# A change to a kernel

A Trainium2 kernel in raw Bass. Each change is traced through the code before it is run; then its result is given, and at the end why.

## The inputs

From the reference program:

~~~python
kernel_name = 'mk_seq_postln_d1_jaxref_r8_ed8a14'
~~~

The reference program's inputs, by name, type and shape:

~~~text
L0_attn_hidden_states: float32 [2, 1024, 512]
L0_attn_Wq: float32 [4096, 512]
L0_attn_Wk: float32 [1024, 512]
L0_attn_Wv: float32 [1024, 512]
L0_attn_Wo: float32 [512, 4096]
L0_ffn_W_base: float32 [512, 512]
L0_ffn_b_base: float32 [512]
L0_ffn_W_router: float32 [8, 512]
L0_ffn_b_router: float32 [8]
L0_ffn_lora_A: float32 [8, 512, 16]
L0_ffn_lora_B: float32 [8, 16, 512]
~~~

## The kernel

This version passes the check below. Parts that the changes do not touch are left out, as marked.

~~~python
from contextlib import ExitStack
import concourse.bass as bass
from concourse import mybir
from concourse.alu_op_type import AluOpType as ALU
ACT = mybir.ActivationFunctionType
AX = mybir.AxisListType
F32 = mybir.dt.float32
F32R = mybir.dt.float32r
BF16 = mybir.dt.bfloat16
P = 128
HEADS_PER_KV = 4
EPS = 1e-5
# ... lines 13 to 25 left out
def attention_ffn(nc, xT, x, wqT, wkvT, woT, loraB, b_base, b_router, cosT, sinT, ranks, out):
    B, S, E = x.shape
    KV = woT.shape[0]
    H = HEADS_PER_KV
    D = wkvT.shape[2] // 2
    C = E // P
    T = S // P
    TV = T - 1
    KEYS = TV * P
    R = loraB.shape[0]
    NEXP = b_router.shape[0]
    RANK = R // NEXP
    HP = H * P
# ... lines 39 to 41 left out
    with ctx:
        def sb(name, shape, dt=F32):
            return ctx.enter_context(nc.sbuf_tensor(name, shape, dt))
        def sem(name):
            return ctx.enter_context(nc.semaphore(name))
        x_hi = sb("x_hi", [P, C, S], F32R)
        x_lo = sb("x_lo", [P, C, S], F32R)
# ... lines 49 to 51 left out
        k_next = sb("k_next", [P, S])
# ... lines 53 to 57 left out
        q_lo = sb("q_lo", [P, 2, H, 2 * P], F32R)
# ... lines 59 to 61 left out
        oT_hi = sb("oT_hi", [P, HP], F32R)
        oT_lo = sb("oT_lo", [P, HP], F32R)
        wq_hi = sb("wq_hi", [P, C, HP], F32R)
        wq_lo = sb("wq_lo", [P, C, HP], F32R)
        wkv_hi = sb("wkv_hi", [P, C, 2 * D], F32R)
        wkv_lo = sb("wkv_lo", [P, C, 2 * D], F32R)
        wo_hi = sb("wo_hi", [P, H, E], F32R)
        wo_lo = sb("wo_lo", [P, H, E], F32R)
        lb_hi = sb("lb_hi", [P, E], F32R)
        lb_lo = sb("lb_lo", [P, E], F32R)
        stage = [sb(f"stage{i}", [P, 2 * HP]) for i in range(2)]
        rope_a = sb("rope_a", [P, 2 * 2 * P])
        rope_s = sb("rope_s", [P, 2 * 2 * P])
# ... lines 75 to 83 left out
        h_sb = sb("h_sb", [P, T, R + NEXP])
        bb = sb("bb", [P, E])
        small = sb("small", [P, 3 * T + 2 * NEXP + 4])
        stats = sb("stats", [P, T, 6])
        mv = sb("mv", [P, T, 2])
# ... lines 89 to 93 left out
        z = sb("z", [P, T, NEXP])
        zs = sb("zs", [P, T, NEXP])
        zc = sb("zc", [P, T, NEXP])
        zk = sb("zk", [P, T, NEXP])
        zt = sb("zt", [P, T, NEXP])
        wts = sb("wts", [P, T, NEXP])
        kz, tau, rk = (small[:, i * T:(i + 1) * T] for i in range(3))
        br = small[:, 3 * T:3 * T + NEXP]
        rank = small[:, 3 * T + NEXP:3 * T + 2 * NEXP]
        eps = small[:, 3 * T + 2 * NEXP:3 * T + 2 * NEXP + 1]
        ps_s = ctx.enter_context(nc.psum_tensor("ps_s", [P, 2, 1024], F32))
# ... lines 105 to 113 stand in the diff
        stage_in = [sem("stage_in0"), sem("stage_in1")]
        stage1_free = sem("stage1_free")
        wkv_split, wq_split, wo_split = sem("wkv_split"), sem("wq_split"), sem("wo_split")
        lb_split = sem("lb_split")
        w_hi_done = sem("w_hi_done")
        xh_done = sem("xh_done")
        xl_done = sem("xl_done")
        proj_ready = sem("proj_ready")
        half_swapped = sem("half_swapped")
        rope_cos, rope_swapped, rope_sin, rope_sum = (sem("rope_cos"), sem("rope_swapped"), sem("rope_sin"), sem("rope_sum"))
        q_hi_done, q_split = sem("q_hi_done"), sem("q_split")
        k_hi_done, k_split = sem("k_hi_done"), sem("k_split")
        v_proj, vT_copied, v_turned, v_copied = sem("v_proj"), sem("vT_copied"), sem("v_turned"), sem("v_copied")
# ... lines 127 to 135 left out
        pT_hi_done, pT_split = sem("pT_hi_done"), sem("pT_split")
        o_ready = sem("o_ready")
        oT_hi_done, oT_split = sem("oT_hi_done"), sem("oT_split")
# ... lines 139 to 144 stand in the diff
        f_biased = sem("f_biased")
        f_gated, f_gT, f_gT_hi, f_gT_lo = sem("f_gated"), sem("f_gT"), sem("f_gT_hi"), sem("f_gT_lo")
        f_out, f_sum, f_stat2, f_std2, f_rstd2, f_done = (sem("f_out"), sem("f_sum"), sem("f_stat2"), sem("f_std2"), sem("f_rstd2"), sem("f_done"))
        stored = sem("stored")
        def rope_slot(g, what, last):
            order = []
            for gg in range(T):
                if not last or gg <= 4:
                    order.append((gg, "q"))
                if not last and gg in (1, 2):
# ... lines 155 to 160 stand in the diff
        def counts(eng, b, kv):
            n = b * KV + kv
            held = {k: eng.snap(n * k) for k in (1, 2, 5, 8, 10, T * H, T * TV)}
            held["nb"] = eng.snap(n + b)
            def after(dn):
                def at(k, c):
                    return held[k] + ((dn if k == "nb" else dn * k) + c)
                return at
            return after
        def wait_apart(eng, s, count):
            eng.wait_ge(s, count)
            eng.sem_inc(waits_passed, 1)
        def tiles_of_batch(eng, b, tile):
            after = counts(eng, b, 0)
            tile(0, after(0), last=False, first=True)
            with eng.Fori(0, KV - 1) as kv:
                after = counts(eng, b, kv)
# ... lines 178 to 180 left out
            after = counts(eng, b, KV - 1)
# ... lines 182 to 186 left out
        def _(sp):
            sp.dma_start(cos_sb[:], cosT).then_inc(consts_in, 16)
            sp.dma_start(sin_sb[:], sinT).then_inc(consts_in, 16)
            sp.dma_start(rank, ranks.rearrange("(a n) -> a n", a=1).broadcast_to([P, NEXP])).then_inc(consts_in, 16)
            sp.dma_start(br, b_router.rearrange("(a n) -> a n", a=1).broadcast_to([P, NEXP])).then_inc(consts_in, 16)
            sp.dma_start(bb[:], b_base.rearrange("(a n) -> a n", a=1).broadcast_to([P, E])).then_inc(consts_in, 16)
            def load(i, src):
# ... lines 194 to 208 stand in the diff
                    sp.wait_ge(wq_split, nb + 1)
                    load(0, of_group(wkvT, kv + 1))
                    sp.wait_ge(stage1_free, n2b + 1)
                    load(1, of_group(woT, kv)[:, 0:2])
                    sp.wait_ge(wkv_split, nb + 2)
                    load(0, of_group(woT, kv)[:, 2:4])
                    sp.wait_ge(stage1_free, n2b + 2)
                    load(1, of_group(wqT, kv + 1)[:, 0:2])
                    sp.wait_ge(wo_split, b * KV + kv + 1)
# ... lines 218 to 228 stand in the diff
            nc.gpsimd.memset(mask_mid[:], 0.0).then_inc(built, 1)
            nc.gpsimd.memset(mask_end[:], 0.0).then_inc(built, 1)
            nc.gpsimd.memset(eps, EPS).then_inc(built, 1)
            pool.wait_ge(built, 4)
            nc.gpsimd.affine_select(out=ident[:], in_=ident[:], compare_op=ALU.not_equal, fill=1.0, base=0,
                                    pattern=[[-1, P]], channel_multiplier=1).then_inc(built, 1)
            for m, end in ((mask_mid, KEYS), (mask_end, KEYS + P)):
                nc.gpsimd.affine_select(out=m[:, 0:P], in_=m[:, 0:P], compare_op=ALU.is_ge, fill=MASKED, base=0,
                                        pattern=[[1, P]], channel_multiplier=-1).then_inc(built, 1)
                nc.gpsimd.affine_select(out=m[:, end - P:end], in_=m[:, end - P:end], compare_op=ALU.is_ge,
                                        fill=MASKED, base=0, pattern=[[-1, P]],
                                        channel_multiplier=1).then_inc(built, 1)
            def split(i, loaded, hi, lo, width, hi_count):
                wait_apart(pool, stage_in[i], loaded)
                src = stage[i][:, 0:width]
                nc.gpsimd.tensor_scalar(hi, src, 1.0, 1.0, ALU.mult, ALU.mult).then_inc(w_hi_done, 1)
                pool.wait_ge(w_hi_done, hi_count)
                return nc.gpsimd.tensor_tensor(lo, src, hi.bitcast(F32), ALU.subtract)
            def chunks(t, a=0, z_=C):
                return t[:, a:z_].rearrange("p c n -> p (c n)")
            def norm(at, dn, j, h):
# ... lines 250 to 260 stand in the diff
                split(0, in0 + 16, chunks(wkv_hi), chunks(wkv_lo), 2 * HP, hi0 + 1).then_inc(wkv_split, 1)
                split(1, in1 + 16, chunks(wq_hi, 0, 2), chunks(wq_lo, 0, 2), 2 * HP, hi0 + 2)\
                    .then_inc(stage1_free, 1)
                split(0, in0 + 32, chunks(wq_hi, 2, 4), chunks(wq_lo, 2, 4), 2 * HP, hi0 + 3)\
# ... lines 265 to 275 stand in the diff
                def tile(g, at, last, first=False):
                    dn, j = following(g)
                    if g == 0:
                        pool.wait_ge(v_proj, at(2, 2))
                        split(0, at(2, 0) * 16 + at(1, 0) * 16 + b2_16 + 16 * 3, chunks(wkv_hi), chunks(wkv_lo),
                              2 * HP, at(5, 4) + b4).then_inc(wkv_split, 1)
                    if not last and g in (2, 3):
                        times_sin(at, rope_slot(g - 1, "k", last), (g - 2) * 512, 512, 1)
                    if not (last and g == T - 1):
                        for h in range(H):
                            norm(at, dn, j, h)
                    if not last or g <= 4:
                        times_sin(at, rope_slot(g, "q", last), ((g + 3) // 2) % 4 * 2 * P, 2 * P, 2)
# ... lines 289 to 295 left out
                    if g == 4:
                        pool.wait_ge(proj_ready, at(10, rope_slot(4, "q", last) + 1))
                        split(1, at(2, 3) * 16 + b2_16, chunks(wq_hi, 0, 2), chunks(wq_lo, 0, 2), 2 * HP,
                              at(5, 7) + b4).then_inc(stage1_free, 1)
                        split(0, at(2, 0) * 16 + at(1, 0) * 16 + b2_16 + 16 * 5, chunks(wq_hi, 2, 4),
                              chunks(wq_lo, 2, 4), 2 * HP, at(5, 8) + b4).then_inc(wq_split, 1)
                tiles_of_batch(pool, b, tile)
                split(1, (b + 1) * (16 * (2 * KV + 2)), lb_hi[:], lb_lo[:], E, (b + 1) * (5 * KV + 4))\
                    .then_inc(lb_split, 1)
# ... lines 305 to 311 stand in the diff
                nc.tensor.matmul(out_, a_hi, b_hi, start=first, stop=False)
                nc.tensor.matmul(out_, a_hi, b_lo, start=False, stop=False)
                return nc.tensor.matmul(out_, a_lo, b_hi, start=False, stop=last)
            def project_q(bank, pair, half):
                t0 = pair * 2 * P
                for hh in range(2):
                    h = 2 * half + hh
                    for c in range(C):
                        mm = three(bank[:, hh * 2 * P:(hh + 1) * 2 * P], wq_hi[:, c, h * P:(h + 1) * P],
                                   wq_lo[:, c, h * P:(h + 1) * P], x_hi[:, c, t0:t0 + 2 * P],
                                   x_lo[:, c, t0:t0 + 2 * P], c == 0, c == C - 1)
                mm.then_inc(proj_ready, 1)
            def project_kv(bank, which, half):
                w, t0 = which * D, half * 512
                for c in range(C):
                    mm = three(bank, wkv_hi[:, c, w:w + D], wkv_lo[:, c, w:w + D], x_hi[:, c, t0:t0 + 512],
                               x_lo[:, c, t0:t0 + 512], c == 0, c == C - 1)
                mm.then_inc(v_proj if which else proj_ready, 1)
            def turn_v(bank):
                for k in range(4):
                    mm = nc.tensor.transpose(bank[:, k * P:(k + 1) * P], vT[:, k * P:(k + 1) * P], ident[:])
                mm.then_inc(v_turned, 1)
            def scores(at, dn, j, h, fresh=False):
                if j % 2 == 0 and h % 2 == 0:
                    pe.wait_ge(q_split, at(8, dn * 8 + j + h // 2 + 1))
                if not (fresh and h < 2):
                    pe.wait_ge(masked, at(T * H, dn * T * H + j * H + h - 1))
                slot, off = h % 2, (j % 2) * P
                for part, (col, kb, cnt) in enumerate(score_chunks(j, T)[1]):
                    if h == 0 and j == 0:
                        pe.wait_ge(k_split, at(2, 2 * dn + part + 1))
                    mm = three(ps_s[:, slot, col:col + cnt * P],
                               q_hi[:, (j // 2) % 2, h, off:off + P], q_lo[:, (j // 2) % 2, h, off:off + P],
                               k_hi[:, kb * P:(kb + cnt) * P], k_lo[:, kb * P:(kb + cnt) * P], True, True)
                mm.then_inc(s_ready, 1)
            def turn_p(at, g, t):
                if t == 0:
                    pe.wait_ge(normed, at(T * H, (g + 1) * H))
                k = g * TV + t
                pe.wait_ge(pT_split, at(T * TV, k - 1 + CREDIT))
                for h in range(H):
                    mm = nc.tensor.transpose(ps_t[:, k % 2, h * P:(h + 1) * P], p[:, g % 2, h, t * P:(t + 1) * P],
                                             ident[:])
                mm.then_inc(pT_ready, 1)
            def times_v(at, g, t, first=False):
# ... lines 357 to 361 left out
                pe.wait_ge(pT_split, at(T * TV, k + 1 + CREDIT))
                mm = three(ps_o[:], v_hi[:, j, :], v_lo[:, j, :], pT_hi[:, k % 2, :], pT_lo[:, k % 2, :],
                           t == 0, t == TV - 1)
                if t == TV - 1:
                    mm.then_inc(o_ready, 1)
                elif g == T - 1 and t == 3:
                    mm.then_inc(v_used, 1)
            def times_wo(at, g):
# ... lines 370 to 372 left out
                for h in range(H):
                    mm = three(ps_m[:], oT_hi[:, h * P:(h + 1) * P], oT_lo[:, h * P:(h + 1) * P],
                               wo_hi[:, h, :], wo_lo[:, h, :], h == 0, h == H - 1)
                mm.then_inc(wo_ready, 1)
            def projections_read(at, g, last):
                if g == 0:
                    pe.wait_ge(rope_swapped, at(10, 5))
                elif last and g >= 6:
                    pe.wait_ge(y_added, at(8, g - 1))
                elif not last and g in (2, 3):
                    pe.wait_ge(rope_swapped, at(10, rope_slot(g - 1, "k", last) + 1))
# ... lines 384 to 387 left out
                else:
                    pe.wait_ge(rope_swapped, at(10, rope_slot(g - 1, "q", last) + 1))
            def tile(g, at, last, first=False):
# ... lines 391 to 410 left out
                if not last or g <= 4:
                    if g == 5:
                        pe.wait_ge(wq_split, at("nb", 2))
                    if not first:
                        pe.wait_ge(y_added, at(8, g))
                    project_q(ps_m[:], ((g + 3) // 2) % 4, (g + 1) % 2)
# ... lines 417 to 421 left out
                if not last and 1 <= g <= 6:
                    pe.wait_ge(rope_swapped, at(10, rope_slot(g, "q", last) + 1))
                    if g == 1:
                        pe.wait_ge(wkv_split, at("nb", 2))
                    if g in (1, 2):
                        project_kv(ps_m[:], 0, g - 1)
                    elif g in (3, 5):
                        project_kv(ps_m[:], 1, (g - 3) // 2)
                    else:
                        pe.wait_ge(vT_copied, at(2, 3 if g == 4 else 4))
                        turn_v(ps_m[:])
                times_v(at, g, 6)
# ... lines 434 to 460 stand in the diff
                times_wo(atL, 0)
                def turn_y(i):
                    pe.wait_ge(f_norm, b * T + i + 1)
                    if i == 0:
                        pe.wait_ge(pT_split, atL(T * TV, CREDIT))
                    if i >= 2:
                        pe.wait_ge(f_lo, b * T + i - 1)
                    for c in range(C):
                        mm = nc.tensor.transpose(ps_t[:, i % 2, c * P:(c + 1) * P], y[:, i, c * P:(c + 1) * P],
                                                 ident[:])
                    mm.then_inc(f_turned, 1)
                def down(i):
                    pe.wait_ge(f_lo, b * T + i + 1)
                    if i == 0:
                        pe.wait_ge(wkv_split, (b + 1) * (KV + 1))
                        pe.wait_ge(y_added, atL(8, 0))
                    if i >= 2:
                        pe.wait_ge(f_copied, b * T + i - 1)
                    bank = (ps_m, ps_o)[i % 2]
                    for c in range(C):
                        mm = three(bank[:, 0:2 * D], x_hi[:, c, i * P:(i + 1) * P], x_lo[:, c, i * P:(i + 1) * P],
                                   wkv_hi[:, c, :], wkv_lo[:, c, :], c == 0, c == C - 1)
                    mm.then_inc(f_h, 1)
# ... lines 484 to 486 left out
                    down(i)
                    if i + 2 < T:
                        turn_y(i + 2)
# ... lines 490 to 499 stand in the diff
                    if i < 2:
                        pe.wait_ge(f_lo, b * T + T)
                    else:
                        pe.wait_ge(f_gT_lo, b * T + i - 1)
                    nc.tensor.transpose(ps_t[:, i % 2, 0:P], gated[:, i % 2, :], ident[:]).then_inc(f_gT, 1)
                def up(i):
                    pe.wait_ge(f_gT_lo, b * T + i + 1)
# ... lines 507 to 535 stand in the diff
                    nc.scalar.copy(k_hi[:, 0:K_CUT], k_next[:, 0:K_CUT]).then_inc(k_hi_done, 1)
                else:
                    nc.scalar.copy(k_hi[:, K_CUT:S], k_next[:, K_CUT:S])
                    nc.scalar.copy(k_hi[:, S:S + P], k_next[:, 0:P]).then_inc(k_hi_done, 1)
            def v_high(half):
                nc.scalar.copy(v_hi[:, 4 * half:4 * half + 4, :], v_next[:, 4 * half:4 * half + 4, :])\
                    .then_inc(v_hi_done, 1)
            def copy_vT(at, dn, half, bank):
                act.wait_ge(v_proj, at(2, 2 * dn + half + 1))
                if dn or half:
                    act.wait_ge(v_turned, at(2, 2 * dn + half))
                nc.scalar.copy(vT[:], bank).then_inc(vT_copied, 1)
            def copy_v(at, dn, half, bank):
# ... lines 549 to 551 left out
                nc.scalar.copy(v_next[:, 4 * half:4 * half + 4, :].rearrange("p k d -> p (k d)"), bank)\
                    .then_inc(v_copied, 1)
            def exp(at, dn, j, h):
                act.wait_ge(negated, at(T * H, dn * T * H + j * H + h + 1))
                nc.scalar.activation(p[:, j % 2, h, :], p[:, j % 2, h, :], ACT.Exp, bias=neg_max[:, j % 2, h:h + 1],
                                     scale=SCALE, accum_out=row_sum[:, j % 2, h:h + 1]).then_inc(exp_done, 1)
            def p_high(at, g, t):
                k = g * TV + t
                act.wait_ge(pT_ready, at(T * TV, k + 1))
                nc.scalar.copy(pT_hi[:, k % 2, :], ps_t[:, k % 2, :]).then_inc(pT_hi_done, 1)
            def tile(g, at, last, first=False):
# ... lines 563 to 589 left out
                if not last:
                    if g == 6:
                        act.wait_ge(s_ready, at(T * H, T * H))
# ... lines 593 to 599 left out
                nc.scalar.copy(oT_hi[:], ps_o[:]).then_inc(oT_hi_done, 1)
# ... lines 601 to 603 left out
            with act.Fori(0, B) as b:
                at0 = counts(act, b, 0)(0)
                for c in range(C):
                    act.wait_ge(xt_in[c], b * 16 + 16)
# ... lines 608 to 630 stand in the diff
                def h_copy(i):
                    act.wait_ge(f_h, b * T + i + 1)
                    nc.scalar.copy(h_sb[:, i, :], (ps_m, ps_o)[i % 2][:, 0:R + NEXP]).then_inc(f_copied, 1)
                for i in range(T):
                    act.wait_ge(f_turned, b * T + i + 1)
                    nc.scalar.copy(x_hi[:, :, i * P:(i + 1) * P],
                                   ps_t[:, i % 2, :].rearrange("p (c t) -> p c t", c=C)).then_inc(f_hi, 1)
                    if i >= 1:
                        h_copy(i - 1)
                h_copy(T - 1)
                def std_2(i):
# ... lines 642 to 647 stand in the diff
                        act.wait_ge(f_out, b * T + i - 1)
# ... lines 649 to 678 stand in the diff
                dve.wait_ge(k_hi_done, at(2, 2 * dn + part + 1))
                a, z_ = (0, K_CUT) if part == 0 else (K_CUT, S)
                if part:
                    nc.vector.tensor_tensor(k_lo[:, S:S + P], k_next[:, 0:P], k_hi[:, S:S + P].bitcast(F32),
                                            ALU.subtract)
                nc.vector.tensor_tensor(k_lo[:, a:z_], k_next[:, a:z_], k_hi[:, a:z_].bitcast(F32), ALU.subtract)\
                    .then_inc(k_split, 1)
            def v_low(at, dn, half):
                dve.wait_ge(v_hi_done, at(2, 2 * dn + half + 1))
                sl = (slice(None), slice(4 * half, 4 * half + 4), slice(None))
                nc.vector.tensor_tensor(v_lo[sl], v_next[sl], v_hi[sl].bitcast(F32), ALU.subtract)\
                    .then_inc(v_split, 1)
            def mask_max(at, dn, j, h):
                start = score_chunks(j, T)[0]
                mask = mask_end[:, 0:KEYS] if j == 0 else mask_end[:, P:KEYS + P] if j == T - 1 else mask_mid[:]
                u = dn * T * H + j * H + h
                wait_apart(dve, s_ready, at(T * H, u + 1))
                nc.vector.tensor_tensor_reduce(p[:, j % 2, h, :], ps_s[:, h % 2, start:start + KEYS], mask, 1.0,
                                               MASKED, ALU.add, ALU.max,
                                               row_max[:, j % 2, h:h + 1]).then_inc(masked, 1)
                dve.wait_ge(masked, at(T * H, u + 1))
                nc.vector.tensor_scalar(neg_max[:, j % 2, h:h + 1], row_max[:, j % 2, h:h + 1], -SCALE, None,
                                        ALU.mult).then_inc(negated, 1)
            def invert(at, dn, j, h):
                dve.wait_ge(exp_done, at(T * H, dn * T * H + j * H + h + 1))
                nc.vector.reciprocal(row_inv[:, j % 2, h:h + 1], row_sum[:, j % 2, h:h + 1]).then_inc(inverted, 1)
            def p_low(at, g, t):
                k = g * TV + t
                dve.wait_ge(pT_hi_done, at(T * TV, k + 1))
                nc.vector.tensor_tensor(pT_lo[:, k % 2, :], ps_t[:, k % 2, :], pT_hi[:, k % 2, :].bitcast(F32),
                                        ALU.subtract).then_inc(pT_split, 1)
            def add_y(at, g):
                i = (g - 1) % T
                dve.wait_ge(wo_ready, at(8, g))
                nc.vector.tensor_tensor(y[:, i, :], ps_m[:], y[:, i, :], ALU.add).then_inc(y_added, 1)
            def tile(g, at, last, first=False):
# ... lines 715 to 719 left out
                if keys:
                    rk_ = rope_slot(g - 1, "k", last)
                    times_cos(at, rk_, 3 + g, ps_m[:], (g - 2) * 512, 512, 1)
                if more:
                    mask_max(at, dn, j, 0)
                p_low(at, g, 2)
                if more:
                    mask_max(at, dn, j, 1)
                    invert(at, dn, j, 0)
                if keys:
# ... lines 730 to 735 stand in the diff
                    invert(at, dn, j, 1)
                p_low(at, g, 4)
                if more:
                    mask_max(at, dn, j, 3)
                    invert(at, dn, j, 2)
                q = not last or g <= 4
                pair, half = ((g + 3) // 2) % 4, (g + 1) % 2
                if q:
                    r = rope_slot(g, "q", last)
                    times_cos(at, r, 3 + g, ps_m[:], pair * 2 * P, 2 * P, 2)
                if more:
                    invert(at, dn, j, 3)
                p_low(at, g, 5)
                p_low(at, g, 6)
                if q:
                    rotated(at, r, rope_a[:])
# ... lines 752 to 757 left out
                        v_low(at, 1, 0)
                dve.wait_ge(oT_hi_done, at(8, g + 1))
                nc.vector.tensor_tensor(oT_lo[:], ps_o[:], oT_hi[:].bitcast(F32), ALU.subtract)\
# ... lines 761 to 778 stand in the diff
                    nc.vector.tensor_scalar(y[:, i, :], y[:, i, :], mv[:, i, 0:1], rstd[:, i:i + 1], ALU.subtract,
                                            ALU.mult).then_inc(f_norm, 1)
                normalise(0)
                normalise(1)
                for i in range(T):
# ... lines 784 to 787 left out
                    nc.vector.tensor_tensor(x_lo[s], ps_t[:, i % 2, :].rearrange("p (c t) -> p c t", c=C),
                                            x_hi[s].bitcast(F32), ALU.subtract).then_inc(f_lo, 1)
                def each(v):
                    return v.unsqueeze(1).broadcast_to([P, T, NEXP])
                def per_tile(v):
                    return v.unsqueeze(2).broadcast_to([P, T, NEXP])
                dve.wait_ge(f_copied, b * T + T)
                step(nc.vector.tensor_tensor(z[:], h_sb[:, :, R:R + NEXP], each(br), ALU.add))
                for i in range(T):
                    ins = nc.vector.max(zs[:, i, :], z[:, i, :])
                step(ins)
                step(nc.vector.tensor_copy(zc[:, :, 0:1], zs[:, :, 0:1]))
# ... lines 800 to 804 left out
                step(nc.vector.tensor_reduce(kz, zt[:], AX.X, ALU.add))
                step(nc.vector.tensor_tensor(zt[:], each(rank), per_tile(kz), ALU.is_equal))
                step(nc.vector.tensor_tensor(zt[:], zt[:], zc[:], ALU.mult))
                nc.vector.reciprocal(rk, kz)
                step(nc.vector.tensor_reduce(tau, zt[:], AX.X, ALU.add))
                step(nc.vector.scalar_tensor_tensor(tau, tau, -1.0, rk, ALU.add, ALU.mult))
                step(nc.vector.tensor_tensor(wts[:], z[:], per_tile(tau), ALU.subtract))
                step(nc.vector.tensor_scalar(wts[:], wts[:], 0.0, None, ALU.max))
                assert links[0] == LINKS, links
                def gate(i):
                    if i >= 2:
                        dve.wait_ge(f_gT, b * T + i - 1)
                    nc.vector.tensor_tensor(gated[:, i % 2, :].rearrange("p (e r) -> p e r", e=NEXP),
                                            h_sb[:, i, 0:R].rearrange("p (e r) -> p e r", e=NEXP),
                                            wts[:, i, :].unsqueeze(2).broadcast_to([P, NEXP, RANK]),
                                            ALU.mult).then_inc(f_gated, 1)
                def gated_low(i):
                    dve.wait_ge(f_gT_hi, b * T + i + 1)
                    s = slice((i % 2) * P, (i % 2 + 1) * P)
                    nc.vector.tensor_tensor(oT_lo[:, s], ps_t[:, i % 2, 0:P], oT_hi[:, s].bitcast(F32),
                                            ALU.subtract).then_inc(f_gT_lo, 1)
# ... lines 826 to 832 stand in the diff
                    wait_apart(dve, f_stats, b * T + i + 1)
                    nc.vector.bn_aggr(mv2[:, i, :], stats[:, i, :]).then_inc(f_stat2, 1)
                def finish(i):
# ... lines 836 to 838 left out
                    nc.vector.tensor_scalar(y[:, i, :], y[:, i, :], mv2[:, i, 0:1], rstd2[:, i:i + 1],
                                            ALU.subtract, ALU.mult).then_inc(f_done, 1)
# ... lines 841 to 843 left out
                for i in range(T):
                    if i + 1 < T:
                        gated_low(i + 1)
                    if i + 2 < T:
                        gate(i + 2)
                    add(i)
# ... lines 850 to 857 stand in the diff
                for c in range(C):
                    dve.wait_ge(xh_done, b * C + c + 1)
# ... lines 860 to 891 stand in the diff
            for k, a in ins.items()]
    out = nc.dram_tensor("out", out_shape, F32, kind="ExternalOutput").ap()
    attention_ffn(nc, *args, out)
def kernel(**inputs):
# ... lines 896 to 900 left out
    B, S, E = x.shape
    D, KV = 128, wk.shape[0] // 128
    turned = lambda w: w.reshape(KV, w.shape[0] // KV, E).transpose(0, 2, 1)
    lora_a = a["L0_ffn_lora_A"]
    NEXP, _, RANK = lora_a.shape
    down = np.zeros((1, E, 2 * D), np.float32)
    down[0, :, 0:NEXP * RANK] = lora_a.transpose(1, 0, 2).reshape(E, NEXP * RANK)
    down[0, :, NEXP * RANK:NEXP * RANK + NEXP] = a["L0_ffn_W_router"].T
    exponent = (np.arange(0, D, 2, dtype=np.float32) / np.float32(D)).astype(np.float32)
    power = np.power(10000.0, exponent.astype(np.float64)).astype(np.float32)
    inverse = (np.float32(1.0) / power).astype(np.float32)
    angle = (np.arange(S, dtype=np.float32)[None, :] * inverse[:, None]).astype(np.float64)
    cos, sin = np.cos(angle).astype(np.float32), np.sin(angle).astype(np.float32)
    ins = {
# ... lines 915 to 926 left out
    ins = {k: np.ascontiguousarray(v) for k, v in ins.items()}
# ... lines 928 to 931 left out
~~~

## The check

Each version is built for the chip and then run in the instruction-level simulator with its race detector on. The run must end, and the outputs must be finite and agree with the reference within bounds. A version can fail by a data race, a semaphore race, a deadlock, NaN or inf, wrong values, a read of memory that it has not written, or a refusal by the build. The simulator fills memory that was never written with NaN and refuses most reads of bytes that still belong to an earlier tile. The race detector takes semaphore waits and drains, with what follows from them, as order. Queue order serves between TensorE's matmuls and transposes, except in the row-tile case below; on another engine it does not order a compute instruction's write after an earlier compute instruction's read, whatever the distance. It also counts as data races, when nothing orders them, two engines on one PSUM bank and 32-partition quadrant, reads included; two matmuls from different row tiles of one tiling mode into one bank and quadrant; and two Pool instructions in which different Q7 cores both read or both write the same 16 partitions, the cores being counted from each operand's start partition. A wait on an engine's compute instruction covers its earlier compute instructions. Most reads of SBUF or PSUM bytes last written under another tensor's name are refused, padding included.

## Change 1, to the kernel above

~~~diff
--- before.py
+++ after.py
@@ -105,9 +105,15 @@
         ps_t = ctx.enter_context(nc.psum_tensor("ps_t", [P, 2, 512], F32))
         ps_o = ctx.enter_context(nc.psum_tensor("ps_o", [P, 512], F32))
         ps_m = ctx.enter_context(nc.psum_tensor("ps_m", [P, 512], F32))
-        x_raw = p[:, :, :, :].rearrange("p a h k -> p (a h k)")
+        p_flat = p[:, :, :, :].rearrange("p a h k -> p (a h k)")
+        x_raw = p_flat[:, 0:C * S]
+        first_q = [p_flat[:, C * S + i * 4 * P:C * S + (i + 1) * 4 * P] for i in range(6)]
+        assert C * S + 6 * 4 * P <= 2 * H * KEYS
+        first_rope = [(k_next[:, 0:512], rope_s[:]), (k_next[:, 512:1024], rope_a[:])] \
+            + [(first_q[2 * i], first_q[2 * i + 1]) for i in range(3)]
         consts_in = sem("consts_in")
         waits_passed = sem("waits_passed")
+        opened = sem("opened")
         built = sem("built")
         xt_in = [sem(f"xt_in{c}") for c in range(C)]
         y_in = sem("y_in")
@@ -139,6 +145,7 @@
         wo_ready = sem("wo_ready")
         y_added = sem("y_added")
         chain = sem("chain")
+        f_stat1 = sem("f_stat1")
         f_stat, f_std, f_rstd, f_norm = sem("f_stat"), sem("f_std"), sem("f_rstd"), sem("f_norm")
         f_turned, f_hi, f_lo, f_h, f_copied = (sem("f_turned"), sem("f_hi"), sem("f_lo"), sem("f_h"), sem("f_copied"))
         f_stats = sem("f_stats")
@@ -155,6 +162,8 @@
                     order.append((gg, "k"))
             return 5 + order.index((g, what))
         K_CUT = 5 * P
+        def ffn_bank(i):
+            return ps_s[:, i % 2, i // 2 % 2 * E:(i // 2 % 2 + 1) * E]
         CREDIT = 2
         gated = vT[:, 0:2 * P].rearrange("p (a n) -> p a n", a=2)
         block = ctx.enter_context(nc.Block())
@@ -194,15 +203,18 @@
                 sp.dma_start(stage[i][:].rearrange("p (c n) -> p c n", c=src.shape[1]), src).then_inc(stage_in[i], 16)
             def of_group(w, kv):
                 return w[bass.ds(kv, 1)].rearrange("a (c p) n -> p (a c) n", p=P)
+            sp.sem_inc(stored, 1)
             with sp.Fori(0, B) as b:
+                sp.wait_ge(opened, b + 1)
+                load(0, of_group(wkvT, 0))
                 for c in range(C):
                     sp.dma_start(x_raw[:, c * S:(c + 1) * S],
                                  xT[bass.ds(b, 1), c * P:(c + 1) * P, :].rearrange("a p s -> (a p) s"))\
                         .then_inc(xt_in[c], 16)
-                load(0, of_group(wkvT, 0))
                 load(1, of_group(wqT, 0)[:, 0:2])
                 sp.wait_ge(wkv_split, b * (KV + 1) + 1)
                 load(0, of_group(wqT, 0)[:, 2:4])
+                sp.wait_ge(stored, b * (16 * T) + 1)
                 sp.dma_start(y[:], x[bass.ds(b, 1)].rearrange("a (t p) e -> p (a t) e", p=P)).then_inc(y_in, 16)
                 with sp.Fori(0, KV) as kv:
                     nb, n2b = b * (KV + 1) + kv, b * (2 * KV + 1) + kv * 2
@@ -218,11 +230,7 @@
                     load(0, of_group(wqT, kv + 1)[:, 2:4])
                 sp.wait_ge(stage1_free, (b + 1) * (2 * KV + 1))
                 sp.dma_start(stage[1][:, 0:E], loraB).then_inc(stage_in[1], 16)
-                for i in range(T):
-                    sp.wait_ge(f_done, b * T + i + 1)
-                    sp.dma_start(out[bass.ds(b, 1), i * P:(i + 1) * P, :].rearrange("a s e -> (a s) e"),
-                                 y[:, i, :]).then_inc(stored, 16)
-                wait_apart(sp, stored, (b + 1) * (16 * T))
+            sp.wait_ge(stored, B * 16 * T + 1)
         @block.gpsimd
         def _(pool):
             nc.gpsimd.memset(ident[:], 0.0).then_inc(built, 1)
@@ -250,11 +258,12 @@
                 wait_apart(pool, inverted, at(T * H, dn * T * H + j * H + h + 1))
                 nc.gpsimd.tensor_scalar(p[:, j % 2, h, :], p[:, j % 2, h, :], row_inv[:, j % 2, h:h + 1], 1.0,
                                         ALU.mult, ALU.mult).then_inc(normed, 1)
-            def times_sin(at, r, t0, tokens, heads):
+            def times_sin(at, r, t0, tokens, heads, swapped=rope_s[:]):
                 pool.wait_ge(rope_swapped, at(10, r + 1))
-                s = rope_s[:].rearrange("p (h t) -> p h t", h=heads)
+                s = swapped.rearrange("p (h t) -> p h t", h=heads)
                 sn = sin_sb[:, t0:t0 + tokens].unsqueeze(1).broadcast_to([P, heads, tokens])
                 nc.gpsimd.tensor_tensor(s, s, sn, ALU.mult).then_inc(rope_sin, 1)
+            pool.sem_inc(opened, 1)
             with pool.Fori(0, B) as b:
                 hi0 = pool.snap(b * (5 * KV + 4))
                 in0, in1 = pool.snap(b * (16 * (3 * KV + 2))), pool.snap(b * (16 * (2 * KV + 2)))
@@ -265,11 +274,11 @@
                     .then_inc(wq_split, 1)
                 pool.wait_ge(consts_in, 16 * 5)
                 at0 = counts(pool, b, 0)(0)
-                times_sin(at0, 0, 0, 512, 1)
-                times_sin(at0, 1, 512, 512, 1)
-                times_sin(at0, 2, 0, 2 * P, 2)
-                times_sin(at0, 3, 0, 2 * P, 2)
-                times_sin(at0, 4, 2 * P, 2 * P, 2)
+                times_sin(at0, 0, 0, 512, 1, first_rope[0][1])
+                times_sin(at0, 1, 512, 512, 1, first_rope[1][1])
+                times_sin(at0, 2, 0, 2 * P, 2, first_rope[2][1])
+                times_sin(at0, 3, 0, 2 * P, 2, first_rope[3][1])
+                times_sin(at0, 4, 2 * P, 2 * P, 2, first_rope[4][1])
                 for h in range(H):
                     norm(at0, 0, 0, h)
                 b4, b2_16 = pool.snap(b * 4), pool.snap(b * 32)
@@ -305,7 +314,8 @@
                 for i in range(T):
                     pool.wait_ge(f_turned, b * T + i + 1)
                     nc.gpsimd.tensor_tensor(y[:, i, :], y[:, i, :], bb[:], ALU.add).then_inc(f_biased, 1)
-                pool.wait_ge(f_out, (b + 1) * T)
+                pool.sem_inc(opened, 1)
+                pool.wait_ge(f_out, (b + 1) * T - 3)
         @block.tensor
         def _(pe):
             def three(out_, a_hi, a_lo, b_hi, b_lo, first, last):
@@ -434,27 +444,29 @@
             pe.wait_ge(built, 9)
             with pe.Fori(0, B) as b:
                 at0 = counts(pe, b, 0)(0)
-                pe.wait_ge(xl_done, b * C + C)
                 pe.wait_ge(wkv_split, b * (KV + 1) + 1)
-                project_kv(ps_m[:], 0, 0)
-                project_kv(ps_o[:], 0, 1)
-                pe.wait_ge(rope_swapped, at0(10, 1))
-                project_kv(ps_m[:], 1, 0)
-                pe.wait_ge(rope_swapped, at0(10, 2))
-                project_kv(ps_o[:], 1, 1)
+                banks = (ps_m[:], ps_o[:], ps_t[:, 0, :], ps_t[:, 1, :])
+                for c in range(C):
+                    pe.wait_ge(xl_done, b * C + c + 1)
+                    for i, bank in enumerate(banks):
+                        w, t0 = i // 2 * D, i % 2 * 512
+                        mm = three(bank, wkv_hi[:, c, w:w + D], wkv_lo[:, c, w:w + D], x_hi[:, c, t0:t0 + 512],
+                                   x_lo[:, c, t0:t0 + 512], c == 0, c == C - 1)
+                        if c == C - 1:
+                            mm.then_inc(v_proj if i >= 2 else proj_ready, 1)
+                pe.wait_ge(wq_split, b * (KV + 1) + 1)
+                project_q(ps_s[:, 0, 0:512], 0, 0)
+                project_q(ps_s[:, 1, 0:512], 0, 1)
                 pe.wait_ge(vT_copied, at0(2, 1))
                 turn_v(ps_t[:, 0, :])
-                pe.wait_ge(wq_split, b * (KV + 1) + 1)
-                project_q(ps_m[:], 0, 0)
+                pe.wait_ge(rope_swapped, at0(10, 1))
+                project_q(ps_m[:], 1, 0)
                 pe.wait_ge(vT_copied, at0(2, 2))
                 turn_v(ps_t[:, 1, :])
-                project_q(ps_o[:], 0, 1)
-                pe.wait_ge(rope_swapped, at0(10, 3))
-                project_q(ps_m[:], 1, 0)
+                pe.wait_ge(rope_swapped, at0(10, 4))
                 for h in range(H):
                     scores(at0, 0, 0, h, fresh=True)
                 pe.wait_ge(v_copied, at0(2, 2))
-                pe.wait_ge(rope_swapped, at0(10, 4))
                 tiles_of_batch(pe, b, tile)
                 atL = counts(pe, b, KV)(0)
                 pe.wait_ge(y_added, atL(8, -1))
@@ -490,10 +502,10 @@
                 def base(i):
                     if i == 0:
                         pe.wait_ge(wq_split, (b + 1) * (KV + 1))
-                    if i >= 2:
-                        pe.wait_ge(f_sum, b * T + i - 1)
+                    if i >= 4:
+                        pe.wait_ge(f_sum, b * T + i - 3)
                     for c in range(C):
-                        three(ps_s[:, i % 2, 0:E], x_hi[:, c, i * P:(i + 1) * P], x_lo[:, c, i * P:(i + 1) * P],
+                        three(ffn_bank(i), x_hi[:, c, i * P:(i + 1) * P], x_lo[:, c, i * P:(i + 1) * P],
                               wq_hi[:, c, :], wq_lo[:, c, :], c == 0, False)
                 def turn_g(i):
                     pe.wait_ge(f_gated, b * T + i + 1)
@@ -507,29 +519,31 @@
                     if i == 0:
                         pe.wait_ge(lb_split, b + 1)
                     s = slice((i % 2) * P, (i % 2 + 1) * P)
-                    three(ps_s[:, i % 2, 0:E], oT_hi[:, s], oT_lo[:, s], lb_hi[:], lb_lo[:], False, True)\
+                    three(ffn_bank(i), oT_hi[:, s], oT_lo[:, s], lb_hi[:], lb_lo[:], False, True)\
                         .then_inc(f_out, 1)
-                base(0)
-                base(1)
+                for i in range(4):
+                    base(i)
                 turn_g(0)
                 for i in range(T):
                     if i + 1 < T:
                         turn_g(i + 1)
                     up(i)
-                    if i + 2 < T:
-                        base(i + 2)
+                    if i + 4 < T:
+                        base(i + 4)
         @block.scalar
         def _(act):
             def swap(at, r, bank):
                 act.wait_ge(rope_cos, at(10, r + 1))
-                if r > 0:
+                dst = first_rope[r][1] if r < 5 else rope_s[:]
+                if r >= 5:
                     act.wait_ge(rope_sum, at(10, r))
-                nc.scalar.copy(rope_s[0:D // 2, :], bank[D // 2:D, :]).then_inc(half_swapped, 1)
-                nc.scalar.copy(rope_s[D // 2:D, :], bank[0:D // 2, :]).then_inc(rope_swapped, 1)
+                nc.scalar.copy(dst[0:D // 2, :], bank[D // 2:D, :]).then_inc(half_swapped, 1)
+                nc.scalar.copy(dst[D // 2:D, :], bank[0:D // 2, :]).then_inc(rope_swapped, 1)
             def q_high(at, r, pair, half):
                 act.wait_ge(rope_sum, at(10, r + 1))
+                src = first_rope[r][0] if r < 5 else rope_a[:]
                 nc.scalar.copy(q_hi[:, pair % 2, 2 * half:2 * half + 2, :],
-                               rope_a[:].rearrange("p (h t) -> p h t", h=2)).then_inc(q_hi_done, 1)
+                               src.rearrange("p (h t) -> p h t", h=2)).then_inc(q_hi_done, 1)
             def k_high(at, r, part):
                 act.wait_ge(rope_sum, at(10, r + 1))
                 if part == 0:
@@ -608,23 +622,25 @@
                     nc.scalar.copy(x_hi[:, c, :], x_raw[:, c * S:(c + 1) * S]).then_inc(xh_done, 1)
                 swap(at0, 0, ps_m)
                 swap(at0, 1, ps_o)
-                copy_vT(at0, 0, 0, ps_m[:])
+                copy_vT(at0, 0, 0, ps_t[:, 0, :])
                 k_high(at0, 1, 0)
                 k_high(at0, 1, 1)
+                swap(at0, 2, ps_s[:, 0, 0:512])
                 copy_v(at0, 0, 0, ps_t[:, 0, :])
-                copy_vT(at0, 0, 1, ps_o[:])
-                swap(at0, 2, ps_m)
+                copy_vT(at0, 0, 1, ps_t[:, 1, :])
                 q_high(at0, 2, 0, 0)
+                swap(at0, 3, ps_s[:, 1, 0:512])
                 copy_v(at0, 0, 1, ps_t[:, 1, :])
-                swap(at0, 3, ps_o)
                 q_high(at0, 3, 0, 1)
                 swap(at0, 4, ps_m)
+                exp(at0, 0, 0, 0)
                 q_high(at0, 4, 1, 0)
+                exp(at0, 0, 0, 1)
                 act.wait_ge(v_copied, at0(2, 2))
                 v_high(0)
+                exp(at0, 0, 0, 2)
                 v_high(1)
-                for h in range(H):
-                    exp(at0, 0, 0, h)
+                exp(at0, 0, 0, 3)
                 tiles_of_batch(act, b, tile)
                 act.wait_ge(f_stat, b * T + T)
                 nc.scalar.activation(std[:], mv[:, :, 1], ACT.Sqrt, bias=eps, scale=1.0).then_inc(f_std, 1)
@@ -642,6 +658,10 @@
                     act.wait_ge(f_stat2, b * T + i + 1)
                     nc.scalar.activation(std2[:, i:i + 1], mv2[:, i, 1:2], ACT.Sqrt, bias=eps, scale=1.0)\
                         .then_inc(f_std2, 1)
+                def store(i):
+                    act.wait_ge(f_done, b * T + i + 1)
+                    act.dma_start(out[bass.ds(b, 1), i * P:(i + 1) * P, :].rearrange("a s e -> (a s) e"),
+                                  y[:, i, :]).then_inc(stored, 16)
                 for i in range(T):
                     act.wait_ge(f_gT, b * T + i + 1)
                     if i >= 2:
@@ -649,30 +669,36 @@
                     nc.scalar.copy(oT_hi[:, (i % 2) * P:(i % 2 + 1) * P], ps_t[:, i % 2, 0:P]).then_inc(f_gT_hi, 1)
                     if i >= 2:
                         std_2(i - 2)
+                    if i >= 3:
+                        store(i - 3)
                 std_2(T - 2)
+                store(T - 3)
                 std_2(T - 1)
-                act.wait_ge(f_out, (b + 1) * T)
+                store(T - 2)
+                store(T - 1)
         @block.vector
         def _(dve):
             def times_cos(at, r, q_before, bank, t0, tokens, heads):
-                if r > 0:
+                dst = first_rope[r][0] if r < 5 else rope_a[:]
+                if r >= 5:
                     dve.wait_ge(rope_sum, at(10, r))
-                if q_before > 0:
                     dve.wait_ge(q_split, at(8, q_before))
                 dve.wait_ge(proj_ready, at(10, r + 1))
                 cs = cos_sb[:, t0:t0 + tokens].unsqueeze(1).broadcast_to([P, heads, tokens])
-                nc.vector.tensor_tensor(rope_a[:].rearrange("p (h t) -> p h t", h=heads),
+                nc.vector.tensor_tensor(dst.rearrange("p (h t) -> p h t", h=heads),
                                         bank.rearrange("p (h t) -> p h t", h=heads), cs, ALU.mult)\
                     .then_inc(rope_cos, 1)
             def rotated(at, r, dst):
                 dve.wait_ge(rope_cos, at(10, r + 1))
                 dve.wait_ge(rope_sin, at(10, r + 1))
-                nc.vector.tensor_tensor(dst, rope_a[:], rope_s[:], ALU.add).then_inc(rope_sum, 1)
+                a, s = first_rope[r] if r < 5 else (rope_a[:], rope_s[:])
+                nc.vector.tensor_tensor(dst, a, s, ALU.add).then_inc(rope_sum, 1)
             def q_low(at, qn, r, pair, half):
                 dve.wait_ge(rope_sum, at(10, r + 1))
                 dve.wait_ge(q_hi_done, at(8, qn + 1))
                 sl = (slice(None), pair % 2, slice(2 * half, 2 * half + 2), slice(None))
-                nc.vector.tensor_tensor(q_lo[sl], rope_a[:].rearrange("p (h t) -> p h t", h=2),
+                src = first_rope[r][0] if r < 5 else rope_a[:]
+                nc.vector.tensor_tensor(q_lo[sl], src.rearrange("p (h t) -> p h t", h=2),
                                         q_hi[sl].bitcast(F32), ALU.subtract).then_inc(q_split, 1)
             def k_low(at, dn, r, part):
                 dve.wait_ge(rope_sum, at(10, r + 1))
@@ -730,6 +756,9 @@
                     rotated(at, rk_, k_next[:, (g - 2) * 512:(g - 1) * 512])
                 if not first:
                     add_y(at, g)
+                    if last and g >= 2:
+                        dve.wait_ge(y_added, at(8, g - 1))
+                        tile_stats(g - 2)
                 p_low(at, g, 3)
                 if more:
                     mask_max(at, dn, j, 2)
@@ -761,18 +790,26 @@
                     .then_inc(oT_split, 1)
                 if not last and g == 7:
                     v_low(at, 1, 1)
-            LINKS = NEXP + 14
+            def tile_stats(i):
+                nc.vector.bn_stats(stats[:, i, :], y[:, i, :]).then_inc(f_stat1, 1)
+            LINKS = NEXP + 13
             def feed_forward(b):
                 links = [0]
                 def step(ins):
                     links[0] += 1
                     ins.then_inc(chain, 1)
                     wait_apart(dve, chain, b * LINKS + links[0])
-                for i in range(T):
-                    ins = nc.vector.bn_stats(stats[:, i, :], y[:, i, :])
-                step(ins)
-                for i in range(T):
+                atL = counts(dve, b, KV)(0)
+                dve.wait_ge(y_added, atL(8, -1))
+                tile_stats(T - 2)
+                wait_apart(dve, f_stat1, b * T + T - 1)
+                for i in range(T - 1):
                     nc.vector.bn_aggr(mv[:, i, :], stats[:, i, :]).then_inc(f_stat, 1)
+                add_y(atL, 0)
+                dve.wait_ge(y_added, atL(8, 0))
+                tile_stats(T - 1)
+                wait_apart(dve, f_stat1, b * T + T)
+                nc.vector.bn_aggr(mv[:, T - 1, :], stats[:, T - 1, :]).then_inc(f_stat, 1)
                 dve.wait_ge(f_std, b + 1)
                 step(nc.vector.reciprocal(rstd[:], std[:]))
                 def normalise(i):
@@ -826,7 +863,7 @@
                 def add(i):
                     dve.wait_ge(f_out, b * T + i + 1)
                     dve.wait_ge(f_biased, b * T + i + 1)
-                    nc.vector.tensor_tensor(y[:, i, :], ps_s[:, i % 2, 0:E], y[:, i, :], ALU.add)\
+                    nc.vector.tensor_tensor(y[:, i, :], ffn_bank(i), y[:, i, :], ALU.add)\
                         .then_inc(f_sum, 1)
                     dve.wait_ge(f_sum, b * T + i + 1)
                     nc.vector.bn_stats(stats[:, i, :], y[:, i, :]).then_inc(f_stats, 1)
@@ -850,8 +887,8 @@
                     if i >= 1:
                         finish(i - 1)
                 finish(T - 1)
+            dve.sem_inc(pT_split, CREDIT)
             dve.wait_ge(built, 9)
-            dve.sem_inc(pT_split, CREDIT)
             dve.wait_ge(consts_in, 16 * 5)
             with dve.Fori(0, B) as b:
                 at0 = counts(dve, b, 0)(0)
@@ -860,32 +897,32 @@
                     nc.vector.tensor_tensor(x_lo[:, c, :], x_raw[:, c * S:(c + 1) * S], x_hi[:, c, :].bitcast(F32),
                                             ALU.subtract).then_inc(xl_done, 1)
                 times_cos(at0, 0, 0, ps_m[:], 0, 512, 1)
-                rotated(at0, 0, k_next[:, 0:512])
                 times_cos(at0, 1, 0, ps_o[:], 512, 512, 1)
-                rotated(at0, 1, k_next[:, 512:1024])
+                times_cos(at0, 2, 0, ps_s[:, 0, 0:512], 0, 2 * P, 2)
+                rotated(at0, 0, first_rope[0][0])
+                rotated(at0, 1, first_rope[1][0])
                 k_low(at0, 0, 1, 0)
+                times_cos(at0, 3, 0, ps_s[:, 1, 0:512], 0, 2 * P, 2)
+                rotated(at0, 2, first_rope[2][0])
                 k_low(at0, 0, 1, 1)
-                times_cos(at0, 2, 0, ps_m[:], 0, 2 * P, 2)
-                rotated(at0, 2, rope_a[:])
                 q_low(at0, 0, 2, 0, 0)
-                times_cos(at0, 3, 1, ps_o[:], 0, 2 * P, 2)
-                rotated(at0, 3, rope_a[:])
+                rotated(at0, 3, first_rope[3][0])
                 q_low(at0, 1, 3, 0, 1)
-                times_cos(at0, 4, 2, ps_m[:], 2 * P, 2 * P, 2)
-                rotated(at0, 4, rope_a[:])
+                times_cos(at0, 4, 0, ps_m[:], 2 * P, 2 * P, 2)
+                mask_max(at0, 0, 0, 0)
+                rotated(at0, 4, first_rope[4][0])
+                mask_max(at0, 0, 0, 1)
+                invert(at0, 0, 0, 0)
                 q_low(at0, 2, 4, 1, 0)
+                mask_max(at0, 0, 0, 2)
+                invert(at0, 0, 0, 1)
                 v_low(at0, 0, 0)
+                mask_max(at0, 0, 0, 3)
+                invert(at0, 0, 0, 2)
                 v_low(at0, 0, 1)
-                for h in range(H):
-                    mask_max(at0, 0, 0, h)
-                    if h:
-                        invert(at0, 0, 0, h - 1)
-                invert(at0, 0, 0, H - 1)
+                invert(at0, 0, 0, 3)
                 dve.wait_ge(y_in, b * 16 + 16)
                 tiles_of_batch(dve, b, tile)
-                atL = counts(dve, b, KV)(0)
-                add_y(atL, 0)
-                dve.wait_ge(y_added, atL(8, 0))
                 feed_forward(b)
 def program(nc, ins, out_shape):
     args = [nc.dram_tensor(f"in_{k}", a.shape, mybir.dt.from_np(a.dtype), kind="ExternalInput").ap()
~~~

### Trace

1. Hunks in order.
- `p_flat`, `x_raw`, `first_q`, `first_rope`: scratch views of `p`, `k_next`, `rope_a` and `rope_s`; new semaphore `opened`.
- New semaphore `f_stat1`; `ffn_bank` spreads FFN output over four banks of `ps_s`.
- SP: waits on `opened`, loads `wkvT` first, guards the `y` load with `stored`, loses the stores; one final wait.
- Pool: `times_sin` takes a buffer; `opened` is incremented; the last wait becomes `f_out` at `(b+1)*T-3`.
- PE: the prologue uses `ps_m`, `ps_o`, `ps_t` and `ps_s`; `base` runs four ahead.
- ACT: prologue reordered; stores issued here; the `f_out` wait removed.
- DVE: per-tile statistics, LINKS changed, `ffn_bank` in `add`, prologue reordered, credit increment moved.

2. Extents. The PSUM shapes and the tile code fit T=8, H=4, C=4, E=512, S=1024. `p` holds 2·4·896=7168 columns. `x_raw` takes 0..4095 and the six `first_q` pieces 4096..7167, so the assert holds exactly. `p[:,0]` is 0..3583 and `p[:,1]` starts at 3584.

3. Can `mask_max` overwrite scratch still in use? With j=0 it writes only columns below 3584, over `x_raw`. PE passed every `xl_done` before the scores whose `s_ready` DVE waits for, and `xl_done` follows ACT's read. With j=1, h=0 covers 3584..4479, h=1 4480..5375, h=2 5376..6271 and h=3 6272..7167. The r=2, 3 and 4 pairs lie at 4096, 5120 and 6144. PE does not wait on `q_split` again at odd j, so r=4 needs another line. DVE issues `q_low(at0, 2, 4, 1, 0)`, then `mask_max(at0, 0, 0, 2)`, which waits on its own `masked` and so covers the earlier read. ACT's read is behind `q_hi_done`, and Pool's write behind `rope_sin`. Closed.

4. Rope scratch handoff. r=0 uses `k_next` and `rope_s`, r=1 `k_next` and `rope_a`. Each `rotated` waits `rope_cos` and `rope_sin` at r+1. At r=5, `times_cos` and `swap` wait `rope_sum` 5, past both rotations; the removed waits guarded a reuse that r<5 does not have. DVE also waits `q_split` 3 at r=5.

5. PSUM in the PE prologue. The four interleaved projections fill four separate banks, so each start flag clears only its own. They give `proj_ready` 1 and 2 and `v_proj` 1 and 2. Q goes to `ps_s` slots 0 and 1, first columns (`proj_ready` 3, 4). `turn_v(ps_t[:, 0, :])` waits `vT_copied` 1, hence ACT's read of that bank. `project_q(ps_m[:], 1, 0)` waits `rope_swapped` 1, itself after `rope_cos` 1. The second `turn_v` waits `vT_copied` 2. Scores wait `rope_swapped` 4, past both readers of both slots. The later `ps_t` use follows `v_copied` 2.

6. Is there a cycle in the prologue?
- DVE reaches cos 0, 1, 2 with PE's `proj_ready` 1, 2 and 3. ACT swaps 0 and 1, Pool gives sin 1 and 2, and rotations reach `rope_sum` 2, releasing both `k_high`.
- ACT then does swap 2; `v_turned` 1 releases `copy_v`, then `copy_vT` 2. DVE's cos 3 needs only `proj_ready` 4. `rope_sum` 3 releases `q_high` and swap 3.
- `proj_ready` 5 needs `vT_copied` 1 and `rope_swapped` 1, both available. Cos 4 precedes `mask_max` 0; the score needs `vT_copied` 2, `rope_swapped` 4, `q_split` 1 and `k_split`, all from earlier positions.
- ACT runs swap 4, exp 0, `q_high` 4; DVE runs mask 0, rotated 4, mask 1, invert 0, q_low 4. Rotation 4 comes before invert 0, and exp 0 needs only mask 0. v_high 0 follows exp 1 and precedes exp 2, while v_low 0 precedes mask 3. Nothing turns back on itself.

7. Early loading for the next batch. SP waits `opened`, raised after Pool passed all eight `f_turned`; PE's reads of `p` are before them. Stage 0's last split precedes Pool norms whose `normed` PE awaited. Stage 1 needs more: is the `lb` split's read of `stage[1]` finished? `f_turned` does not cover it. `pool.sem_inc(opened, 1)` follows that split and the bias additions on Pool. The Trainium skill's PSUM page warns that a sequencer increment is no completion signal on silicon. The check states that a wait on an engine's compute instruction covers its earlier compute instructions, so under that rule this is ordered; it remains the thinnest edge.

8. Weight reuse. PE order is up(3), base(7), up(4). Pool's wait reaches 5 of 8 in a batch, which is up(4), so all reads of `wq_hi` and of `wkv_hi` are over. `lb_hi` is rewritten only at the next batch's end. ACT lost its `f_out` wait, but `store(T - 1)` waits for all `f_done`, hence for DVE's `f_out` wait, before `x_hi` is rewritten.

9. FFN banks. i=0,1,2,3 give banks 0,2,1,3 of `ps_s`. base(4) waits `f_sum` 1 and base(7) waits 4, the former occupant each time. For add(0), DVE needs turn_g(1) and up(0), both issued before base(4). Middle trip i=3: base(7) waits on add(3), which needs turn_g(4) and up(3), both earlier. Each bank keeps its open sum until its own `up`.

10. Statistics. At last-group g=2, `y_added` at 8n+1 precedes `tile_stats(0)`; g=7 gives 5. After the loop, 8KV−1 covers tile 6, and 8KV covers tile 7. `f_stat1` is awaited at 7 then 8, `f_stat` totals 8. One `step` vanished and LINKS falls from NEXP+14 to NEXP+13. The `f_stat1` waits also order the reads of `y` before `normalise` writes.

11. Stores. ACT's DMA waits `f_done` i+1. In trip i, store(i−3) needs finish(i−3), whose std was issued one trip earlier; after the loop std_2(6), store(5), std_2(7), store(6), store(7) keep that order. Finish details at lines 836 to 838 are left out. `stored` starts at 1 and reaches 129 after a batch; SP awaits the full total before loading `y`, and batch b's stores depend on that load through `y_in`, so no other increment can meet it. The final wait, B·128+1, is exact.

12. Moving the CREDIT increment earlier on DVE changes no count. No SBUF is added, and every new compute operand is on an engine that may use its memory. The riskiest new access is the next load of `stage[1]` after Pool's `lb` split, ordered by `sp.wait_ge(opened, b + 1)` on an increment queued behind it. The printed lines point to a pass.

Verdict before the run: it passes the check (chance of passing: 83 in 100).

### Result

The version failed with a data race.

~~~text
RaceCondition: Single-core race (core 0)
WRITE(stage1) without proper synchronization with prior op READ(stage1) which is Pool instruction #439, but this WRITE is only synchronized with Pool instructions through #438. The current op is SDMA packets on HWDGE queue of SP (qSPDynamicHW) engines 0,1,2,3,4,5,6,7,8,9,10,11,12,13,14,15 (#59 on engine 0).
Prior Instruction I-852 :  PL TensorTensor wait:S[w_hi_done]>=R[Pool_tmp_849] out=[dt.float32r@lb_lo_set:[[512, 128], [1, 512]]] in=[dt.float32@stage1_set:[[1024, 128], [1, 512]], dt.float32@lb_hi_set:[[512, 128], [1, 512]]] op=AluOpType.subtract  update:S[lb_split]++1
Current Instruction I-87 :  SP DMACopy out=[dt.float32@stage1_set:[[1024, 128], [512, 2], [1, 512]]] in=[dt.float32@in_wqT_set:[[512, 128], [65536, 2], [1, 512]]] queue=qSPDynamicHW mode=Copy oob_is_err=True cce_op=AluOpType.bypass single_packet=False ant_dge_precooked=True  update:S[stage_in1]+=16
~~~

## Trying a fix

The next batch's load(1, of_group(wqT, 0)[:, 0:2]) writes stage1 while ordered only through Pool #438, the split's high half awaited by w_hi_done. Pool #439, the subtract that reads stage1, writes lb_lo and raises lb_split, is not covered. Step 7 treats pool.sem_inc(opened, 1) as covering it, but that increment belongs to no compute instruction, and Pool only waits for f_turned before it, never for lb_split or f_biased. The change set this off: SP formerly waited for all stores, behind f_done, f_out and PE's lb_split wait. A repair can put #439's completion before opened. Waiting for lb_split b + 1 there keeps the early load. The other old data under this signal, p and stage0, are covered through PE, f_turned and normed; y is guarded by stored.

~~~diff
--- before.py
+++ after.py
@@ -315,4 +315,5 @@
                     pool.wait_ge(f_turned, b * T + i + 1)
                     nc.gpsimd.tensor_tensor(y[:, i, :], y[:, i, :], bb[:], ALU.add).then_inc(f_biased, 1)
+                pool.wait_ge(lb_split, b + 1)
                 pool.sem_inc(opened, 1)
                 pool.wait_ge(f_out, (b + 1) * T - 3)
~~~

Each batch raises lb_split once, so b + 1 is exact, and its only producer is already issued; no deadlock follows. The wait orders #439 before opened and SP's load, and the next lb_split increment comes later on Pool. No count or space changes. The remaining risk is a later race hidden by this one, in the overlapped second batch or the left-out lines; the printed handoffs of p, y, PSUM and weights look closed, so a pass is likely. Chance of passing: 88 in 100.

The patched version passed the check.

The run confirms that waiting for `lb_split` at `b + 1` before `opened` clears the race, and that no further fault shows in the check; the patched version was not run on a chip. The patch cures the fault. It gives up only any release of SP before the subtract has finished. The early loads, the stores on ACT and the rest of the change remain. The wait could also stand right after the `split`.

## Why change 1 failed

The deciding rule is in the Trainium skill's PSUM page: a sequencer increment waits for the dispatch of earlier instructions, not for their completion. Pool's bare increment therefore carries only what Pool has already awaited. Before the change, each SP batch ended on `stored`, with PE's `pe.wait_ge(lb_split, b + 1)` behind it. A chip is exposed as well, since no line orders the read before the DMA. The eight additions and the earlier loads probably make the window narrow; not run.

The trace in hindsight. Step 7 went wrong. It found the exact pair and even cited the page's warning, then closed with "The check states that a wait on an engine's compute instruction covers its earlier compute instructions, so under that rule this is ordered". That rule needs an increment attached to an engine instruction, so being queued after the split proves nothing. The `f_turned` waits do not help either: they come from PE, whose `lb_split` wait stands later, in `up(0)`. Step 12 repeated the error by calling the access "ordered".

Step 6 has a small slip: with r=3, `swap` waits only for `rope_cos`, and `rope_sum` 3 merely holds `q_high` ahead of it on ACT. The conclusion there is unaffected.

To carry over. When a change replaces a chain of completion waits by a bare `sem_inc` on a compute engine's queue, list each earlier instruction of that engine whose buffer is handed over. For each compute instruction among them, find a wait on its own or a later compute instruction's attached increment, or an explicit drain of that engine before the `sem_inc`. That wait may stand on the same engine before the `sem_inc`, on another engine whose later signal is awaited before the `sem_inc`, or on the engine that takes the buffer over.
